# A change to a kernel

A Trainium2 kernel in raw Bass. Each change is traced through the code before it is run; then its result is given, and at the end why.

## The inputs

From the reference program:

~~~python
kernel_name = 'mk_xattn_ffn_d1_seqx_r8_d59c8d'
~~~

The reference program's inputs, by name, type and shape:

~~~text
x: float32 [64, 64, 256]
ctx_1024: float32 [64, 64, 128]
fside_BxSx2_0: float32 [64, 64, 2]
L0_xattn_Wq: float32 [256, 256]
L0_xattn_Wkv: float32 [128, 512]
L0_xattn_Wout: float32 [256, 256]
L0_xattn_bout: float32 [256]
L0_ffn_Wg: float32 [8, 256]
L0_ffn_W1: float32 [8, 176, 256]
L0_ffn_W2: float32 [8, 176, 256]
L0_ffn_W3: float32 [8, 256, 176]
~~~

## The kernel

This version passes the check below. Parts that the changes do not touch are left out, as marked.

~~~python
import math
from contextlib import ExitStack
import numpy as np
import concourse.bass as bass
from concourse import mybir
P = 128
ALU = mybir.AluOpType
ACT = mybir.ActivationFunctionType
F32 = mybir.dt.float32
BF16 = mybir.dt.bfloat16
I32 = mybir.dt.int32
U32 = mybir.dt.uint32
AX_X = mybir.AxisListType.X
MAGIC = 1.5 * 2.0 ** 23
EPS = 1e-5
class Turn:
    def __init__(self, i, c, u=2):
        self.i, self.c, self.u = i, c, u
    def plus(self, d):
        return Turn(self.i, self.c + d, self.u)
    def times(self, m, d=0):
        return self.i * (self.u * m) + (self.c * m + d)
    @property
    def n(self):
        return self.times(1)
    def slot(self, ring):
        return self.c % ring
    def round(self, ring):
        return self.i * (self.u // ring) + self.c // ring
    @property
    def par(self):
        return self.slot(2)
    @property
    def half(self):
        return self.round(2)
    def within(self, end):
        return not isinstance(self.i, int) or 0 <= self.n < end
def xattn_ffn_kernel(nc, x, ctx_in, pos, Wq, Wkv, Wout, bout, Wg, W1, W2, W3, out):
    B, N, D = x.shape
    CD = ctx_in.shape[2]
    E, H, _ = W1.shape
    TOKENS = B * N
    T = TOKENS // P
    KC = D // P
    HEADS, HD = 32, 8
    GH = 8
    G = HEADS // GH
    GW = GH * HD
    SCALE = float(np.float32(1.0) / np.sqrt(np.float32(HD)))
    HA = 96
    HB = H - HA
    OVER = HA - HB
    RC = TOKENS + P
    NBLK = 2 * TOKENS // P + E - 1
    SPARE = E - 1
    RW = D + 1
    NOWHERE = 1 << 20
    assert N == 64 and P == 2 * N and T % 2 == 0 and NBLK % 4 == 3 and CD == P and D == 2 * P
    x_rows = x.rearrange("b n d -> (b n) d")
# ... lines 60 to 62 left out
    routed = nc.dram_tensor("routed_rows", (E * RC + SPARE * P, RW), F32, kind="Internal").ap()
    results = nc.dram_tensor("result_rows", (2 * TOKENS, D), F32, kind="Internal").ap()
    with ExitStack() as es:
        def sb(name, shape, dt=F32):
            return es.enter_context(nc.sbuf_tensor(name, shape, dt))
        def sem(name):
            return es.enter_context(nc.semaphore(name))
        banks = [es.enter_context(nc.psum_tensor(f"bank{n}", [P, 512], F32)) for n in range(8)]
        ps_l, ps_pt, ps_qk, ps_vo, ps_nd, ps_tr = banks[0:2], banks[2:4], banks[4], banks[5], banks[6], banks[7]
        xres = sb("xres", [P, T, D])
        ctx_sb = sb("ctx_sb", [P, 2, CD])
        xn = sb("xn", [P, 2, D])
        stats = sb("stats", [P, 2, 6])
        mv1 = sb("mv1", [P, 2, 2])
        rstd1 = sb("rstd1", [P, 2])
        mv2 = sb("mv2", [P, 2, 2])
        rstd2 = sb("rstd2", [P, 2])
# ... lines 80 to 85 left out
        rot = sb("rot", [P, 512])
        kT = sb("kT", [P, 2, G, N])
        qbd = sb("qbd", [P, 2, G, P])
        km = sb("km", [P, 2, G, GH, N])
        vst = sb("vst", [P, 2, 2 * HEADS // 2, 32])
        rowmax = sb("rowmax", [P, 2, GH])
        shifted = sb("shifted", [P, 2, 512])
# ... lines 93 to 96 left out
        xs = sb("xs", [P, 2, 2, RW])
        x2T = sb("x2T", [P, D])
        top8 = sb("top8", [P, 8])
        idx8 = sb("idx8", [P, 8], U32)
        idxf = sb("idxf", [P, 2])
        onehot = sb("onehot", [P, 2, E])
        chosen = sb("chosen", [P, E], BF16)
        seen = sb("seen", [P, E], BF16)
        place = sb("place", [P, E])
        place2 = sb("place2", [P, 2, E])
        slotf = sb("slotf", [P, 2])
        slots = sb("slots", [P, 2, 2], I32)
        topv = sb("topv", [P, T, 2])
        ident = sb("ident", [P, P])
        tri = sb("tri", [P, P], BF16)
        ones_bf = sb("ones_bf", [P, P], BF16)
# ... lines 113 to 115 left out
        bout_sb = sb("bout_sb", [P, D])
# ... lines 117 to 123 left out
        region = sb("region", [P, E])
# ... lines 125 to 134 left out
        wgT = sb("wgT", [P, KC, E])
# ... lines 136 to 156 left out
        RB = 4
# ... lines 158 to 170 left out
        in_tile = [sem("in_even"), sem("in_odd")]
# ... lines 172 to 179 left out
        stats1_done, mv1_done, rstd1_done, xn_done, xb_done = (
            sem(s) for s in ("stats1_done", "mv1_done", "rstd1_done", "xn_done", "xb_done"))
        eps1_done, eps2_done = sem("eps1_done"), sem("eps2_done")
        xT_done, xT_sb, qk_done, v_done, v_sb = (sem(s) for s in ("xT_done", "xT_sb", "qk_done", "v_done", "v_sb"))
        rope_done, rot_done = sem("rope_done"), sem("rot_done")
        kT_done, kT_sb, qT_done, qT_sb, km_done = (sem(s) for s in ("kT_done", "kT_sb", "qT_done", "qT_sb", "km_done"))
        l_done, max_done, shift_done, exp_done, pt_done, pt_sb, pv_done = (
            sem(s) for s in ("l_done", "max_done", "shift_done", "exp_done", "pt_done", "pt_sb", "pv_done"))
        rden_done, norm_done, out_done, x1_done = (sem(s) for s in ("rden_done", "norm_done", "out_done", "x1_done"))
        stats2_done, mv2_done, rstd2_done, x2n_done = (
            sem(s) for s in ("stats2_done", "mv2_done", "rstd2_done", "x2n_done"))
        x2T_done, x2T_sb, gate_done, top_done, rank_done, rank_read, slot_done = (
            sem(s) for s in ("x2T_done", "x2T_sb", "gate_done", "top_done", "rank_done", "rank_read", "slot_done"))
        route_step = sem("route_step")
        chosen_done = sem("chosen_done")
        scattered = [sem("scattered_even"), sem("scattered_odd")]
# ... lines 196 to 208 left out
        N_POOL_CONST, N_DVE_CONST, N_W = 9, 13, 6
        NWT = E * KC * 2 + E
# ... lines 211 to 234 left out
        def apart(eng):
            eng.sem_inc(waits_over, 1)
        def wait_past(eng, semaphore, value):
            if not (isinstance(value, int) and value <= 0):
                eng.wait_ge(semaphore, value)
        def pipeline(eng, body):
            def do(stage, t, *args):
                if t.within(T):
                    stage(t, *args)
            for c in range(-3, 3):
                body(do, Turn(0, c))
            with eng.Fori(1, (T - 4) // 2) as i:
                body(do, Turn(i, 1))
                body(do, Turn(i, 2))
            for c in range(T - 3, T + 2):
                body(do, Turn(0, c))
        def blocks(eng, body, before, after, prepare=None):
            def do(stage, b):
                if b.within(NBLK):
                    stage(b)
            for c in range(-before, 7):
                body(do, Turn(0, c, 4))
            with eng.Fori(1, (NBLK - 7) // 4) as i:
                if prepare:
                    prepare(i)
                for c in range(3, 7):
                    body(do, Turn(i, c, 4))
            for c in range(NBLK - 4, NBLK + after):
                body(do, Turn(0, c, 4))
        def upto(value):
            return min(value, T) if isinstance(value, int) else value
        @block.sync
        def _(sp):
            def load_tile(t):
                wait_past(sp, xn_done, t.n - 1)
                apart(sp)
                wait_past(sp, xT_done, t.n - 1)
                apart(sp)
                sp.dma_start(xres[:, bass.ds(t.n, 1), :].rearrange("p a d -> p (a d)"),
                             x_rows[bass.ds(t.times(P), P), :]).then_inc(in_tile[t.par], 16)
                sp.dma_start(ctx_sb[:, t.par, :], ctx_rows[bass.ds(t.times(P), P), :]).then_inc(in_tile[t.par], 16)
            load_tile(Turn(0, 0))
            sp.dma_start(wkv_raw[:], Wkv).then_inc(w_in, 16)
# ... lines 278 to 325 left out
        def _(pool):
# ... lines 327 to 355 left out
            def rstd_of_x1(t):
                pool.wait_ge(mv2_done, t.n + 1)
                wait_past(pool, rstd2_done, t.n)
                apart(pool)
                nc.gpsimd.tensor_scalar(var_eps2[:], mv2[:, t.par, 1:2], EPS, None, ALU.add).then_inc(eps2_done, 1)
                pool.wait_ge(eps2_done, t.n + 1)
                wait_past(pool, x2n_done, t.times(3))
                nc.gpsimd.tensor_tensor(rstd2[:, t.par:t.par + 1], var_eps2[:], minus_half[:], ALU.pow)\
                    .then_inc(rstd2_done, 1)
            def add_bias(t):
                pool.wait_ge(w_in, 16 * N_W)
                pool.wait_ge(xn_done, t.n + 1)
                xt = xres[:, bass.ds(t.n, 1), :].rearrange("p a d -> p (a d)")
                nc.gpsimd.tensor_tensor(xt, xt, bout_sb[:], ALU.add).then_inc(xb_done, 1)
            def rotate(t):
                pool.wait_ge(rope_done, t.n + 1)
                wait_past(pool, qT_done, t.n)
                nc.gpsimd.tensor_tensor(rot[:], rope_a[:], rope_b[:], ALU.add).then_inc(rot_done, 1)
            def mask_keys(t):
                pool.wait_ge(kT_sb, t.n + 1)
                wait_past(pool, l_done, t.times(G, -G))
                for g in range(G):
                    nc.gpsimd.tensor_tensor(km[:, t.par, g], kT[:, t.par, g].unsqueeze(1).broadcast_to([P, GH, N]),
                                            mask[:].unsqueeze(2).broadcast_to([P, GH, N]), ALU.mult)\
                        .then_inc(km_done, 1)
            def scatter(t):
                pool.wait_ge(slot_done, t.n + 1)
                apart(pool)
                for k in range(2):
                    nc.gpsimd.indirect_dma_start(
                        routed[:, :], bass.IndirectOffsetOnAxis(ap=slots[:, t.par, k:k + 1], axis=0),
                        xs[:, t.par, k, :], None).then_inc(scattered[t.par], 16)
            pool.wait_ge(dve_const, N_DVE_CONST)
            def body(do, t):
                do(mask_keys, t.plus(1))
                do(scatter, t.plus(-3))
                do(rotate, t.plus(2))
                do(rstd_of_x, t.plus(3))
                do(add_bias, t.plus(2))
                do(rstd_of_x1, t.plus(-1))
            pipeline(pool, body)
            scatter(Turn(0, T - 1))
            def take_dest(b):
                pool.wait_ge(blk_in[b.slot(RB)], b.round(RB) * 16 + 16)
                wait_past(pool, y_out[b.slot(RB)], b.round(RB) * 16)
                apart(pool)
                nc.gpsimd.tensor_copy(blk_dest[:, b.slot(RB):b.slot(RB) + 1], xb[:, b.slot(RB), D:RW])\
                    .then_inc(dest_done, 1)
# ... lines 404 to 414 left out
            def ffn_body(do, b):
                do(take_dest, b)
                do(store_block, b.plus(-2))
            blocks(pool, ffn_body, 0, 2)
        @block.vector
        def _(dve):
            V = nc.vector
            def stats_of_x(t):
                dve.wait_ge(in_tile[t.par], t.half * 32 + 32)
                wait_past(dve, mv1_done, t.n)
                apart(dve)
                V.bn_stats(stats[:, 0, :], xres[:, bass.ds(t.n, 1), :].rearrange("p a d -> p (a d)"))\
                    .then_inc(stats1_done, 1)
                dve.wait_ge(stats1_done, t.n + 1)
                wait_past(dve, xn_done, t.n - 1)
                apart(dve)
                V.bn_aggr(mv1[:, t.par, :], stats[:, 0, :]).then_inc(mv1_done, 1)
            def normalise_x(t):
                dve.wait_ge(rstd1_done, t.n + 1)
                wait_past(dve, xT_done, t.n - 1)
                V.tensor_scalar(xn[:, t.par, :], xres[:, bass.ds(t.n, 1), :].rearrange("p a d -> p (a d)"),
                                mv1[:, t.par, 0:1], rstd1[:, t.par:t.par + 1], ALU.subtract, ALU.mult)\
                    .then_inc(xn_done, 1)
            def rope(t):
                dve.wait_ge(qk_done, t.n + 1)
                wait_past(dve, rot_done, t.n)
                cos = cos_t[:, bass.ds(t.n, 1), :].rearrange("p a c -> p (a c)")
                V.tensor_tensor(rope_a[:].rearrange("p (s c) -> p s c", c=4),
                                ps_qk[:].rearrange("p (s c) -> p s c", c=4),
                                cos.unsqueeze(1).broadcast_to([P, P, 4]), ALU.mult)
                for i in range(2):
                    sn = sin_t[:, bass.ds(t.n, 1), i, :].rearrange("p a c -> p (a c)")
                    o = rope_b[:].rearrange("p (s i h c) -> p s i h c", s=2 * G, i=2, c=4)[:, :, i]
                    q = ps_qk[:].rearrange("p (s i h c) -> p s i h c", s=2 * G, i=2, c=4)[:, :, 1 - i]
                    ins = V.tensor_tensor(o, q, sn.unsqueeze(1).unsqueeze(1).broadcast_to([P, 2 * G, GH, 4]), ALU.mult)
                ins.then_inc(rope_done, 1)
            def shift(t, g):
                l = ps_l[g % 2][:].rearrange("p (h k) -> p h k", k=N)
                dve.wait_ge(l_done, t.times(G, g + 1))
                wait_past(dve, shift_done, t.times(G, g - 1))
                V.tensor_reduce(rowmax[:, g % 2, :], l, AX_X, ALU.max).then_inc(max_done, 1)
                dve.wait_ge(max_done, t.times(G, g + 1))
                wait_past(dve, exp_done, t.times(G, g - 1))
                V.tensor_tensor(shifted[:, g % 2, :].rearrange("p (h k) -> p h k", k=N), l,
                                rowmax[:, g % 2, :].unsqueeze(2).broadcast_to([P, GH, N]), ALU.subtract)\
                    .then_inc(shift_done, 1)
            def normalise_attn(t):
                dve.wait_ge(pv_done, t.times(2, 2))
                wait_past(dve, norm_done, t.n)
                V.reciprocal(rden[:], ps_nd[:, D:2 * D]).then_inc(rden_done, 1)
                dve.wait_ge(rden_done, t.n + 1)
                wait_past(dve, out_done, t.n)
                V.tensor_tensor(attnT[:], ps_nd[:, 0:D], rden[:], ALU.mult).then_inc(norm_done, 1)
            def residual(t):
                xt = xres[:, bass.ds(t.n, 1), :].rearrange("p a d -> p (a d)")
                dve.wait_ge(out_done, t.n + 1)
                dve.wait_ge(xb_done, t.n + 1)
                V.tensor_tensor(xt, ps_vo[:, 0:D], xt, ALU.add).then_inc(x1_done, 1)
                dve.wait_ge(x1_done, t.n + 1)
                wait_past(dve, mv2_done, t.n)
                apart(dve)
                V.bn_stats(stats[:, 1, :], xt).then_inc(stats2_done, 1)
                dve.wait_ge(stats2_done, t.n + 1)
                wait_past(dve, x2n_done, t.times(3))
                apart(dve)
                V.bn_aggr(mv2[:, t.par, :], stats[:, 1, :]).then_inc(mv2_done, 1)
            def normalise_x1(t):
                xt = xres[:, bass.ds(t.n, 1), :].rearrange("p a d -> p (a d)")
                dve.wait_ge(rstd2_done, t.n + 1)
                wait_past(dve, scattered[t.par], t.half * 32)
                wait_past(dve, x2T_done, t.n)
                for k in range(2):
                    V.tensor_scalar(xs[:, t.par, k, 0:D], xt, mv2[:, t.par, 0:1], rstd2[:, t.par:t.par + 1],
                                    ALU.subtract, ALU.mult).then_inc(x2n_done, 1)
                V.tensor_copy(xs[:, t.par, :, D:RW],
                              dest[:, bass.ds(t.n, 1), :].rearrange("p a k -> p (a k)").unsqueeze(2))\
                    .then_inc(x2n_done, 1)
            def choose(t):
                scores = ps_tr[:, 0:E]
                dve.wait_ge(gate_done, t.n + 1)
                wait_past(dve, slot_done, t.n)
                apart(dve)
                V.max(top8[:], scores).then_inc(route_step, 1)
                dve.wait_ge(route_step, t.times(6, 1))
                apart(dve)
                V.max_index(idx8[:], top8[:], scores).then_inc(route_step, 1)
                V.tensor_copy(topv[:, bass.ds(t.n, 1), :].rearrange("p a k -> p (a k)"), top8[:, 0:2])
                dve.wait_ge(route_step, t.times(6, 2))
                V.tensor_copy(idxf[:], idx8[:, 0:2]).then_inc(route_step, 1)
                dve.wait_ge(route_step, t.times(6, 3))
                V.tensor_tensor(onehot[:], iota_e[:].unsqueeze(1).broadcast_to([P, 2, E]),
                                idxf[:].unsqueeze(2).broadcast_to([P, 2, E]), ALU.is_equal).then_inc(route_step, 1)
                dve.wait_ge(route_step, t.times(6, 4))
                wait_past(dve, rank_done, t.n)
                V.tensor_tensor(chosen[:], onehot[:, 0, :], onehot[:, 1, :], ALU.add).then_inc(top_done, 1)
            def allot(t):
                dve.wait_ge(rank_done, t.n + 1)
                wait_past(dve, chosen_done, t.n)
                V.tensor_tensor(place[:], ps_tr[:, E:2 * E], region[:], ALU.add).then_inc(rank_read, 1)
                V.tensor_tensor(seen[:], seen[:], chosen[:], ALU.add).then_inc(chosen_done, 1)
                dve.wait_ge(rank_read, t.n + 1)
                V.tensor_tensor(place2[:], onehot[:], place[:].unsqueeze(1).broadcast_to([P, 2, E]), ALU.mult)\
                    .then_inc(route_step, 1)
                dve.wait_ge(route_step, t.times(6, 5))
                V.tensor_reduce(slotf[:], place2[:], AX_X, ALU.add).then_inc(route_step, 1)
                dve.wait_ge(route_step, t.times(6, 6))
                V.tensor_copy(slots[:, t.par, :], slotf[:]).then_inc(slot_done, 1)
            steps = [0]
            def step(ins):
                steps[0] += 1
                ins.then_inc(dve_step, 1)
                dve.wait_ge(dve_step, steps[0])
# ... lines 527 to 558 left out
            V.tensor_scalar(af, af, 3.1415925, -3.1415925, ALU.min, ALU.max).then_inc(rope_tables, 1)
            dve.wait_ge(rope_tables, 4)
            def body(do, t):
                do(normalise_x1, t.plus(-2))
                do(shift, t, 1)
                do(normalise_attn, t.plus(-1))
                do(shift, t, 2)
                do(stats_of_x, t.plus(3))
                do(rope, t.plus(2))
                do(shift, t, 3)
                do(choose, t.plus(-2))
                do(normalise_x, t.plus(3))
                do(residual, t.plus(-1))
                do(shift, t.plus(1), 0)
                do(allot, t.plus(-2))
            pipeline(dve, body)
            dve.wait_ge(cnt_done, 1)
            tabs = [0]
            def tab(ins):
                tabs[0] += 1
                ins.then_inc(tab_step, 1)
                dve.wait_ge(tab_step, tabs[0])
# ... lines 581 to 619 left out
            def copy_y(b):
                dve.wait_ge(y_done, b.n + 1)
                wait_past(dve, y_out[b.slot(RB)], b.round(RB) * 16)
                V.tensor_copy(y_sb[:, b.slot(RB), :], ps_y[b.par][:, 0:D]).then_inc(y_copied, 1)
# ... lines 624 to 645 left out
        def _(act):
            S = nc.scalar
# ... lines 648 to 658 left out
                                           ps_vo[64 * o:64 * o + 64, D:2 * D].rearrange(
                                               "p (j q d) -> p j q d", q=2, d=HD)[:, :, q], ACT.Copy)
                ins.then_inc(v_sb, 1)
            def copy_kT(t):
                act.wait_ge(kT_done, t.n + 1)
                wait_past(act, km_done, t.times(G, -G))
                for b in range(2):
                    ins = S.activation(kT[64 * b:64 * b + 64, t.par], ps_tr[0:64, :].rearrange(
                        "p (g b k) -> p g b k", g=G, b=2)[:, :, b], ACT.Copy)
                ins.then_inc(kT_sb, 1)
            def copy_qT(t):
                act.wait_ge(qT_done, t.n + 1)
                wait_past(act, l_done, t.times(G, -G))
                for b in range(2):
                    ins = S.activation(qbd[64 * b:64 * b + 64, t.par, :, 64 * b:64 * b + 64], ps_tr[0:64, :].rearrange(
                        "p (g b k) -> p g b k", g=G, b=2)[:, :, b], ACT.Copy)
                ins.then_inc(qT_sb, 1)
            def exponential(t, g):
                act.wait_ge(shift_done, t.times(G, g + 1))
                wait_past(act, pt_done, t.times(G, g - 1))
                S.activation(expd[:, g % 2, :], shifted[:, g % 2, :], ACT.Exp, scale=SCALE).then_inc(exp_done, 1)
            def copy_pT(t, g):
                act.wait_ge(pt_done, t.times(G, g + 1))
                wait_past(act, pv_done, t.times(2, g // 2 - 1))
                S.activation(pT[:, g, :], ps_pt[g % 2][:], ACT.Copy).then_inc(pt_sb, 1)
            def copy_x2T(t):
                act.wait_ge(x2T_done, t.n + 1)
                wait_past(act, gate_done, t.n)
                S.activation(x2T[:], ps_tr[:, 0:D], ACT.Copy).then_inc(x2T_sb, 1)
# ... lines 688 to 695 left out
                .then_inc(wg_sb, 1)
            act.wait_ge(dve_const, N_DVE_CONST)
            def body(do, t):
                do(copy_kT, t.plus(1))
                do(exponential, t, 1)
                do(copy_xT, t.plus(2))
                do(copy_pT, t, 0)
                do(copy_qT, t.plus(1))
                do(exponential, t, 2)
                do(copy_v, t.plus(1))
                do(copy_pT, t, 1)
                do(copy_x2T, t.plus(-2))
                do(exponential, t, 3)
                do(copy_pT, t, 2)
                do(exponential, t.plus(1), 0)
                do(copy_pT, t, 3)
            pipeline(act, body)
            for n in range(0, NWT, 2):
                act.wait_ge(wt_done, n + 1)
# ... lines 715 to 726 left out
            def ffn_body(do, b):
                do(silu, b)
                do(copy_xbT, b.plus(1))
# ... lines 730 to 738 left out
        def _(pe):
            M = nc.tensor
            def transpose_x(t):
                pe.wait_ge(xn_done, t.n + 1)
                pe.wait_ge(in_tile[t.par], t.half * 32 + 32)
                wait_past(pe, kT_sb, t.n)
                for c in range(KC):
                    M.transpose(ps_tr[:, c * P:(c + 1) * P], xn[:, t.par, c * P:(c + 1) * P], ident[:])
                M.transpose(ps_tr[:, D:D + P], ctx_sb[:, t.par, :], ident[:]).then_inc(xT_done, 1)
# ... lines 748 to 759 left out
                        ins = M.matmul(ps_vo[64 * o:64 * o + 64, D + b * P:D + (b + 1) * P],
                                       xT[:, t.par, D + 64 * b:D + 64 * b + 64], wv_p[:, o, :], start=True, stop=True)
                ins.then_inc(v_done, 1)
            def transpose_rot(first, done):
                apart(pe)
                for g in range(G):
                    ins = M.transpose(ps_tr[0:GW, g * P:(g + 1) * P], rot[:, first + g * GW:first + (g + 1) * GW],
                                      ident[:])
                ins.then_inc(done, 1)
            def transpose_k(t):
                pe.wait_ge(rot_done, t.n + 1)
                wait_past(pe, qT_sb, t.n)
                wait_past(pe, rank_read, t.n - 3)
                transpose_rot(D, kT_done)
            def transpose_q(t):
                pe.wait_ge(kT_sb, t.n + 1)
                pe.wait_ge(xT_sb, upto(t.n + 2))
                transpose_rot(0, qT_done)
            def logits(t, g):
                pe.wait_ge(km_done, t.times(G, g + 1))
                if g == 0:
                    pe.wait_ge(qT_sb, t.n + 1)
                wait_past(pe, shift_done, t.times(G, g - 1))
                M.matmul(ps_l[g % 2][:], qbd[:, t.par, g, :], km[:, t.par, g].rearrange("p h k -> p (h k)"),
                         start=True, stop=True).then_inc(l_done, 1)
# ... lines 785 to 808 left out
            def project_out(t):
                pe.wait_ge(norm_done, t.n + 1)
                pe.wait_ge(v_sb, upto(t.n + 3))
                for c in range(KC):
                    ins = M.matmul(ps_vo[:, 0:D], attnT[:, c * P:(c + 1) * P], wout_sb[:, c, :],
                                   start=(c == 0), stop=(c == KC - 1))
                ins.then_inc(out_done, 1)
            def transpose_x1(t):
                pe.wait_ge(x2n_done, t.times(3, 3))
                pe.wait_ge(qT_sb, upto(t.n + 4))
                wait_past(pe, rank_read, t.n)
                for c in range(KC):
                    ins = M.transpose(ps_tr[:, c * P:(c + 1) * P], xs[:, t.par, 0, c * P:(c + 1) * P], ident[:])
                ins.then_inc(x2T_done, 1)
            def score(t):
                pe.wait_ge(x2T_sb, t.n + 1)
                for c in range(KC):
                    ins = M.matmul(ps_tr[:, 0:E], x2T[:, c * P:(c + 1) * P], wgT[:, c, :],
                                   start=(c == 0), stop=(c == KC - 1))
                ins.then_inc(gate_done, 1)
            def rank(t):
                pe.wait_ge(top_done, t.n + 1)
                wait_past(pe, chosen_done, t.n)
                M.matmul(ps_tr[:, E:2 * E], tri[:], chosen[:], start=True, stop=False)
                M.matmul(ps_tr[:, E:2 * E], ones_bf[:], seen[:], start=False, stop=True).then_inc(rank_done, 1)
            pe.wait_ge(pool_const, N_POOL_CONST)
            pe.wait_ge(w_in, 16 * N_W)
            for c in range(KC):
# ... lines 837 to 839 left out
            pe.wait_ge(dve_const, N_DVE_CONST)
            def body(do, t):
                do(logits, t, 2)
                do(transpose_k, t.plus(1))
                do(transpose_p, t, 0)
                do(transpose_x, t.plus(2))
                do(attend, t.plus(-1), 1)
                do(logits, t, 3)
                do(transpose_q, t.plus(1))
                do(transpose_p, t, 1)
                do(project_v, t.plus(1))
                do(project_qk, t.plus(2))
                do(transpose_x1, t.plus(-2))
                do(logits, t.plus(1), 0)
                do(transpose_p, t, 2)
                do(attend, t, 0)
                do(score, t.plus(-2))
                do(project_out, t.plus(-1))
                do(logits, t.plus(1), 1)
                do(transpose_p, t, 3)
                do(rank, t.plus(-2))
            pipeline(pe, body)
            pe.wait_ge(chosen_done, T)
            pe.wait_ge(x1_done, T)
# ... lines 864 to 895 left out
            def load_experts(i):
                pe.load(ahead, exp_i[0:1, bass.ds(i * RB, 2 * RB)])
                experts[:] = [pe.snap(r, min_val=0, max_val=E - 1) for r in ahead]
# ... lines 899 to 936 left out
_INS = ['x', 'ctx_1024', 'fside_BxSx2_0', 'L0_xattn_Wq', 'L0_xattn_Wkv', 'L0_xattn_Wout', 'L0_xattn_bout',
        'L0_ffn_Wg', 'L0_ffn_W1', 'L0_ffn_W2', 'L0_ffn_W3']
def kernel(**inputs):
# ... lines 940 to 945 left out
    for name in _INS:
        a = _np.ascontiguousarray(inputs[name])
        arrays[f"in_{name}_dram"] = a
        args.append(nc.dram_tensor(f"in_{name}_dram", a.shape, _mybir.dt.from_np(a.dtype), kind="ExternalInput").ap())
    args.append(nc.dram_tensor("out_0_dram", (64, 64, 256), _mybir.dt.float32, kind="ExternalOutput").ap())
# ... lines 951 to 954 left out
~~~

## The check

Each version is built for the chip and then run in the instruction-level simulator with its race detector on. The run must end, and the outputs must be finite and agree with the reference within bounds. A version can fail by a data race, a semaphore race, a deadlock, NaN or inf, wrong values, a read of memory that it has not written, or a refusal by the build. The simulator fills memory that was never written with NaN and refuses most reads of bytes that still belong to an earlier tile. The race detector takes semaphore waits and drains, with what follows from them, as order. Queue order serves between TensorE's matmuls and transposes, except in the row-tile case below; on another engine it does not order a compute instruction's write after an earlier compute instruction's read, whatever the distance. It also counts as data races, when nothing orders them, two engines on one PSUM bank and 32-partition quadrant, reads included; two matmuls from different row tiles of one tiling mode into one bank and quadrant; and two Pool instructions in which different Q7 cores both read or both write the same 16 partitions, the cores being counted from each operand's start partition. A wait on an engine's compute instruction covers its earlier compute instructions. Most reads of SBUF or PSUM bytes last written under another tensor's name are refused, padding included.

## Change 1, to the kernel above

~~~diff
--- before.py
+++ after.py
@@ -98,13 +98,11 @@
         x2T = sb("x2T", [P, D])
         top8 = sb("top8", [P, 8])
         idx8 = sb("idx8", [P, 8], U32)
-        idxf = sb("idxf", [P, 2])
         onehot = sb("onehot", [P, 2, E])
         chosen = sb("chosen", [P, E], BF16)
         seen = sb("seen", [P, E], BF16)
         place = sb("place", [P, E])
         place2 = sb("place2", [P, 2, E])
-        slotf = sb("slotf", [P, 2])
         slots = sb("slots", [P, 2, 2], I32)
         topv = sb("topv", [P, T, 2])
         ident = sb("ident", [P, P])
@@ -188,6 +186,7 @@
         rden_done, norm_done, out_done, x1_done = (sem(s) for s in ("rden_done", "norm_done", "out_done", "x1_done"))
         stats2_done, mv2_done, rstd2_done, x2n_done = (
             sem(s) for s in ("stats2_done", "mv2_done", "rstd2_done", "x2n_done"))
+        x2c_done = sem("x2c_done")
         x2T_done, x2T_sb, gate_done, top_done, rank_done, rank_read, slot_done = (
             sem(s) for s in ("x2T_done", "x2T_sb", "gate_done", "top_done", "rank_done", "rank_read", "slot_done"))
         route_step = sem("route_step")
@@ -241,12 +240,12 @@
             def do(stage, t, *args):
                 if t.within(T):
                     stage(t, *args)
-            for c in range(-3, 3):
+            for c in range(-4, 5):
                 body(do, Turn(0, c))
-            with eng.Fori(1, (T - 4) // 2) as i:
+            with eng.Fori(2, (T - 6) // 2) as i:
                 body(do, Turn(i, 1))
                 body(do, Turn(i, 2))
-            for c in range(T - 3, T + 2):
+            for c in range(T - 5, T + 3):
                 body(do, Turn(0, c))
         def blocks(eng, body, before, after, prepare=None):
             def do(stage, b):
@@ -359,9 +358,16 @@
                 apart(pool)
                 nc.gpsimd.tensor_scalar(var_eps2[:], mv2[:, t.par, 1:2], EPS, None, ALU.add).then_inc(eps2_done, 1)
                 pool.wait_ge(eps2_done, t.n + 1)
-                wait_past(pool, x2n_done, t.times(3))
+                wait_past(pool, x2n_done, t.times(2))
                 nc.gpsimd.tensor_tensor(rstd2[:, t.par:t.par + 1], var_eps2[:], minus_half[:], ALU.pow)\
                     .then_inc(rstd2_done, 1)
+            def normalise_x(t):
+                pool.wait_ge(rstd1_done, t.n + 1)
+                wait_past(pool, xT_done, t.n - 1)
+                apart(pool)
+                nc.gpsimd.tensor_scalar(xn[:, t.par, :], xres[:, bass.ds(t.n, 1), :].rearrange("p a d -> p (a d)"),
+                                        mv1[:, t.par, 0:1], rstd1[:, t.par:t.par + 1], ALU.subtract, ALU.mult)\
+                    .then_inc(xn_done, 1)
             def add_bias(t):
                 pool.wait_ge(w_in, 16 * N_W)
                 pool.wait_ge(xn_done, t.n + 1)
@@ -371,15 +377,16 @@
                 pool.wait_ge(rope_done, t.n + 1)
                 wait_past(pool, qT_done, t.n)
                 nc.gpsimd.tensor_tensor(rot[:], rope_a[:], rope_b[:], ALU.add).then_inc(rot_done, 1)
-            def mask_keys(t):
+            def mask_keys(t, first):
                 pool.wait_ge(kT_sb, t.n + 1)
                 wait_past(pool, l_done, t.times(G, -G))
-                for g in range(G):
+                for g in range(first, first + 2):
                     nc.gpsimd.tensor_tensor(km[:, t.par, g], kT[:, t.par, g].unsqueeze(1).broadcast_to([P, GH, N]),
                                             mask[:].unsqueeze(2).broadcast_to([P, GH, N]), ALU.mult)\
                         .then_inc(km_done, 1)
             def scatter(t):
                 pool.wait_ge(slot_done, t.n + 1)
+                pool.wait_ge(x2c_done, t.n + 1)
                 apart(pool)
                 for k in range(2):
                     nc.gpsimd.indirect_dma_start(
@@ -387,14 +394,15 @@
                         xs[:, t.par, k, :], None).then_inc(scattered[t.par], 16)
             pool.wait_ge(dve_const, N_DVE_CONST)
             def body(do, t):
-                do(mask_keys, t.plus(1))
+                do(mask_keys, t.plus(1), 0)
+                do(rstd_of_x1, t.plus(-2))
+                do(mask_keys, t.plus(1), 2)
+                do(rotate, t.plus(2))
+                do(rstd_of_x, t.plus(4))
+                do(normalise_x, t.plus(4))
+                do(add_bias, t.plus(4))
                 do(scatter, t.plus(-3))
-                do(rotate, t.plus(2))
-                do(rstd_of_x, t.plus(3))
-                do(add_bias, t.plus(2))
-                do(rstd_of_x1, t.plus(-1))
             pipeline(pool, body)
-            scatter(Turn(0, T - 1))
             def take_dest(b):
                 pool.wait_ge(blk_in[b.slot(RB)], b.round(RB) * 16 + 16)
                 wait_past(pool, y_out[b.slot(RB)], b.round(RB) * 16)
@@ -425,16 +433,11 @@
                 apart(dve)
                 V.bn_stats(stats[:, 0, :], xres[:, bass.ds(t.n, 1), :].rearrange("p a d -> p (a d)"))\
                     .then_inc(stats1_done, 1)
+            def mean_of_x(t):
                 dve.wait_ge(stats1_done, t.n + 1)
                 wait_past(dve, xn_done, t.n - 1)
                 apart(dve)
                 V.bn_aggr(mv1[:, t.par, :], stats[:, 0, :]).then_inc(mv1_done, 1)
-            def normalise_x(t):
-                dve.wait_ge(rstd1_done, t.n + 1)
-                wait_past(dve, xT_done, t.n - 1)
-                V.tensor_scalar(xn[:, t.par, :], xres[:, bass.ds(t.n, 1), :].rearrange("p a d -> p (a d)"),
-                                mv1[:, t.par, 0:1], rstd1[:, t.par:t.par + 1], ALU.subtract, ALU.mult)\
-                    .then_inc(xn_done, 1)
             def rope(t):
                 dve.wait_ge(qk_done, t.n + 1)
                 wait_past(dve, rot_done, t.n)
@@ -448,77 +451,82 @@
                     q = ps_qk[:].rearrange("p (s i h c) -> p s i h c", s=2 * G, i=2, c=4)[:, :, 1 - i]
                     ins = V.tensor_tensor(o, q, sn.unsqueeze(1).unsqueeze(1).broadcast_to([P, 2 * G, GH, 4]), ALU.mult)
                 ins.then_inc(rope_done, 1)
-            def shift(t, g):
-                l = ps_l[g % 2][:].rearrange("p (h k) -> p h k", k=N)
+            def grouped_logits(g):
+                return ps_l[g % 2][:].rearrange("p (h k) -> p h k", k=N)
+            def peak(t, g):
                 dve.wait_ge(l_done, t.times(G, g + 1))
                 wait_past(dve, shift_done, t.times(G, g - 1))
-                V.tensor_reduce(rowmax[:, g % 2, :], l, AX_X, ALU.max).then_inc(max_done, 1)
+                V.tensor_reduce(rowmax[:, g % 2, :], grouped_logits(g), AX_X, ALU.max).then_inc(max_done, 1)
+            def shift(t, g):
                 dve.wait_ge(max_done, t.times(G, g + 1))
                 wait_past(dve, exp_done, t.times(G, g - 1))
-                V.tensor_tensor(shifted[:, g % 2, :].rearrange("p (h k) -> p h k", k=N), l,
+                V.tensor_tensor(shifted[:, g % 2, :].rearrange("p (h k) -> p h k", k=N), grouped_logits(g),
                                 rowmax[:, g % 2, :].unsqueeze(2).broadcast_to([P, GH, N]), ALU.subtract)\
                     .then_inc(shift_done, 1)
-            def normalise_attn(t):
+            def invert_sums(t):
                 dve.wait_ge(pv_done, t.times(2, 2))
                 wait_past(dve, norm_done, t.n)
                 V.reciprocal(rden[:], ps_nd[:, D:2 * D]).then_inc(rden_done, 1)
+            def normalise_attn(t):
                 dve.wait_ge(rden_done, t.n + 1)
                 wait_past(dve, out_done, t.n)
                 V.tensor_tensor(attnT[:], ps_nd[:, 0:D], rden[:], ALU.mult).then_inc(norm_done, 1)
+            def row(t):
+                return xres[:, bass.ds(t.n, 1), :].rearrange("p a d -> p (a d)")
             def residual(t):
-                xt = xres[:, bass.ds(t.n, 1), :].rearrange("p a d -> p (a d)")
                 dve.wait_ge(out_done, t.n + 1)
                 dve.wait_ge(xb_done, t.n + 1)
-                V.tensor_tensor(xt, ps_vo[:, 0:D], xt, ALU.add).then_inc(x1_done, 1)
+                V.tensor_tensor(row(t), ps_vo[:, 0:D], row(t), ALU.add).then_inc(x1_done, 1)
+            def stats_of_x1(t):
                 dve.wait_ge(x1_done, t.n + 1)
                 wait_past(dve, mv2_done, t.n)
                 apart(dve)
-                V.bn_stats(stats[:, 1, :], xt).then_inc(stats2_done, 1)
+                V.bn_stats(stats[:, 1, :], row(t)).then_inc(stats2_done, 1)
+            def mean_of_x1(t):
                 dve.wait_ge(stats2_done, t.n + 1)
-                wait_past(dve, x2n_done, t.times(3))
+                wait_past(dve, x2n_done, t.times(2))
                 apart(dve)
                 V.bn_aggr(mv2[:, t.par, :], stats[:, 1, :]).then_inc(mv2_done, 1)
             def normalise_x1(t):
-                xt = xres[:, bass.ds(t.n, 1), :].rearrange("p a d -> p (a d)")
                 dve.wait_ge(rstd2_done, t.n + 1)
                 wait_past(dve, scattered[t.par], t.half * 32)
                 wait_past(dve, x2T_done, t.n)
-                for k in range(2):
-                    V.tensor_scalar(xs[:, t.par, k, 0:D], xt, mv2[:, t.par, 0:1], rstd2[:, t.par:t.par + 1],
-                                    ALU.subtract, ALU.mult).then_inc(x2n_done, 1)
+                V.tensor_scalar(xs[:, t.par, 0, 0:D], row(t), mv2[:, t.par, 0:1], rstd2[:, t.par:t.par + 1],
+                                ALU.subtract, ALU.mult).then_inc(x2n_done, 1)
                 V.tensor_copy(xs[:, t.par, :, D:RW],
                               dest[:, bass.ds(t.n, 1), :].rearrange("p a k -> p (a k)").unsqueeze(2))\
                     .then_inc(x2n_done, 1)
-            def choose(t):
-                scores = ps_tr[:, 0:E]
+            def best_scores(t):
                 dve.wait_ge(gate_done, t.n + 1)
                 wait_past(dve, slot_done, t.n)
                 apart(dve)
-                V.max(top8[:], scores).then_inc(route_step, 1)
-                dve.wait_ge(route_step, t.times(6, 1))
+                V.max(top8[:], ps_vo[:, 0:E]).then_inc(route_step, 1)
+            def best_experts(t):
+                dve.wait_ge(route_step, t.times(4, 1))
                 apart(dve)
-                V.max_index(idx8[:], top8[:], scores).then_inc(route_step, 1)
+                V.max_index(idx8[:], top8[:], ps_vo[:, 0:E]).then_inc(route_step, 1)
                 V.tensor_copy(topv[:, bass.ds(t.n, 1), :].rearrange("p a k -> p (a k)"), top8[:, 0:2])
-                dve.wait_ge(route_step, t.times(6, 2))
-                V.tensor_copy(idxf[:], idx8[:, 0:2]).then_inc(route_step, 1)
-                dve.wait_ge(route_step, t.times(6, 3))
+            def mark_choices(t):
+                dve.wait_ge(route_step, t.times(4, 2))
                 V.tensor_tensor(onehot[:], iota_e[:].unsqueeze(1).broadcast_to([P, 2, E]),
-                                idxf[:].unsqueeze(2).broadcast_to([P, 2, E]), ALU.is_equal).then_inc(route_step, 1)
-                dve.wait_ge(route_step, t.times(6, 4))
+                                idx8[:, 0:2].unsqueeze(2).broadcast_to([P, 2, E]), ALU.is_equal).then_inc(route_step, 1)
+            def join_choices(t):
+                dve.wait_ge(route_step, t.times(4, 3))
                 wait_past(dve, rank_done, t.n)
                 V.tensor_tensor(chosen[:], onehot[:, 0, :], onehot[:, 1, :], ALU.add).then_inc(top_done, 1)
-            def allot(t):
+            def place_tokens(t):
                 dve.wait_ge(rank_done, t.n + 1)
                 wait_past(dve, chosen_done, t.n)
-                V.tensor_tensor(place[:], ps_tr[:, E:2 * E], region[:], ALU.add).then_inc(rank_read, 1)
+                V.tensor_tensor(place[:], ps_vo[:, E:2 * E], region[:], ALU.add).then_inc(rank_read, 1)
                 V.tensor_tensor(seen[:], seen[:], chosen[:], ALU.add).then_inc(chosen_done, 1)
+            def select_places(t):
                 dve.wait_ge(rank_read, t.n + 1)
                 V.tensor_tensor(place2[:], onehot[:], place[:].unsqueeze(1).broadcast_to([P, 2, E]), ALU.mult)\
                     .then_inc(route_step, 1)
-                dve.wait_ge(route_step, t.times(6, 5))
-                V.tensor_reduce(slotf[:], place2[:], AX_X, ALU.add).then_inc(route_step, 1)
-                dve.wait_ge(route_step, t.times(6, 6))
-                V.tensor_copy(slots[:, t.par, :], slotf[:]).then_inc(slot_done, 1)
+            def set_slots(t):
+                dve.wait_ge(route_step, t.times(4, 4))
+                with nc.allow_low_precision(reason="sums of one row number and zeros"):
+                    V.tensor_reduce(slots[:, t.par, :], place2[:], AX_X, ALU.add).then_inc(slot_done, 1)
             steps = [0]
             def step(ins):
                 steps[0] += 1
@@ -559,18 +567,30 @@
             V.tensor_scalar(af, af, 3.1415925, -3.1415925, ALU.min, ALU.max).then_inc(rope_tables, 1)
             dve.wait_ge(rope_tables, 4)
             def body(do, t):
+                do(peak, t, 1)
+                do(residual, t.plus(-2))
+                do(shift, t, 1)
+                do(stats_of_x1, t.plus(-2))
+                do(rope, t.plus(2))
+                do(mean_of_x1, t.plus(-2))
+                do(peak, t, 2)
+                do(shift, t, 2)
+                do(invert_sums, t.plus(-1))
                 do(normalise_x1, t.plus(-2))
-                do(shift, t, 1)
                 do(normalise_attn, t.plus(-1))
-                do(shift, t, 2)
-                do(stats_of_x, t.plus(3))
-                do(rope, t.plus(2))
+                do(peak, t, 3)
+                do(best_scores, t.plus(-3))
                 do(shift, t, 3)
-                do(choose, t.plus(-2))
-                do(normalise_x, t.plus(3))
-                do(residual, t.plus(-1))
+                do(best_experts, t.plus(-3))
+                do(stats_of_x, t.plus(4))
+                do(mark_choices, t.plus(-3))
+                do(mean_of_x, t.plus(4))
+                do(join_choices, t.plus(-3))
+                do(peak, t.plus(1), 0)
+                do(place_tokens, t.plus(-3))
                 do(shift, t.plus(1), 0)
-                do(allot, t.plus(-2))
+                do(select_places, t.plus(-3))
+                do(set_slots, t.plus(-3))
             pipeline(dve, body)
             dve.wait_ge(cnt_done, 1)
             tabs = [0]
@@ -659,19 +679,24 @@
                                            ps_vo[64 * o:64 * o + 64, D:2 * D].rearrange(
                                                "p (j q d) -> p j q d", q=2, d=HD)[:, :, q], ACT.Copy)
                 ins.then_inc(v_sb, 1)
+            def transposed_halves(first):
+                for o in range(2):
+                    for b in range(2):
+                        yield o, b, ps_tr[64 * o:64 * o + 64, first:first + D].rearrange(
+                            "p (g b k) -> p g b k", g=G // 2, b=2)[:, :, b]
             def copy_kT(t):
                 act.wait_ge(kT_done, t.n + 1)
                 wait_past(act, km_done, t.times(G, -G))
-                for b in range(2):
-                    ins = S.activation(kT[64 * b:64 * b + 64, t.par], ps_tr[0:64, :].rearrange(
-                        "p (g b k) -> p g b k", g=G, b=2)[:, :, b], ACT.Copy)
+                for o, b, ps in transposed_halves(0):
+                    ins = S.activation(kT[64 * b:64 * b + 64, t.par].rearrange("p (g o) k -> p g o k", o=2)[:, :, o],
+                                       ps, ACT.Copy)
                 ins.then_inc(kT_sb, 1)
             def copy_qT(t):
                 act.wait_ge(qT_done, t.n + 1)
                 wait_past(act, l_done, t.times(G, -G))
-                for b in range(2):
-                    ins = S.activation(qbd[64 * b:64 * b + 64, t.par, :, 64 * b:64 * b + 64], ps_tr[0:64, :].rearrange(
-                        "p (g b k) -> p g b k", g=G, b=2)[:, :, b], ACT.Copy)
+                for o, b, ps in transposed_halves(D):
+                    ins = S.activation(qbd[64 * b:64 * b + 64, t.par, :, 64 * b:64 * b + 64].rearrange(
+                        "p (g o) k -> p g o k", o=2)[:, :, o], ps, ACT.Copy)
                 ins.then_inc(qT_sb, 1)
             def exponential(t, g):
                 act.wait_ge(shift_done, t.times(G, g + 1))
@@ -681,6 +706,10 @@
                 act.wait_ge(pt_done, t.times(G, g + 1))
                 wait_past(act, pv_done, t.times(2, g // 2 - 1))
                 S.activation(pT[:, g, :], ps_pt[g % 2][:], ACT.Copy).then_inc(pt_sb, 1)
+            def copy_x1n(t):
+                act.wait_ge(x2n_done, t.times(2, 1))
+                wait_past(act, scattered[t.par], t.half * 32)
+                S.activation(xs[:, t.par, 1, 0:D], xs[:, t.par, 0, 0:D], ACT.Copy).then_inc(x2c_done, 1)
             def copy_x2T(t):
                 act.wait_ge(x2T_done, t.n + 1)
                 wait_past(act, gate_done, t.n)
@@ -696,19 +725,20 @@
                 .then_inc(wg_sb, 1)
             act.wait_ge(dve_const, N_DVE_CONST)
             def body(do, t):
+                do(copy_pT, t, 0)
                 do(copy_kT, t.plus(1))
+                do(copy_qT, t.plus(1))
                 do(exponential, t, 1)
-                do(copy_xT, t.plus(2))
-                do(copy_pT, t, 0)
-                do(copy_qT, t.plus(1))
+                do(copy_pT, t, 1)
+                do(copy_v, t.plus(1))
                 do(exponential, t, 2)
-                do(copy_v, t.plus(1))
-                do(copy_pT, t, 1)
+                do(copy_xT, t.plus(3))
+                do(copy_pT, t, 2)
+                do(copy_x1n, t.plus(-2))
+                do(exponential, t, 3)
                 do(copy_x2T, t.plus(-2))
-                do(exponential, t, 3)
-                do(copy_pT, t, 2)
+                do(copy_pT, t, 3)
                 do(exponential, t.plus(1), 0)
-                do(copy_pT, t, 3)
             pipeline(act, body)
             for n in range(0, NWT, 2):
                 act.wait_ge(wt_done, n + 1)
@@ -741,7 +771,7 @@
             def transpose_x(t):
                 pe.wait_ge(xn_done, t.n + 1)
                 pe.wait_ge(in_tile[t.par], t.half * 32 + 32)
-                wait_past(pe, kT_sb, t.n)
+                wait_past(pe, qT_sb, t.n - 1)
                 for c in range(KC):
                     M.transpose(ps_tr[:, c * P:(c + 1) * P], xn[:, t.par, c * P:(c + 1) * P], ident[:])
                 M.transpose(ps_tr[:, D:D + P], ctx_sb[:, t.par, :], ident[:]).then_inc(xT_done, 1)
@@ -760,21 +790,15 @@
                         ins = M.matmul(ps_vo[64 * o:64 * o + 64, D + b * P:D + (b + 1) * P],
                                        xT[:, t.par, D + 64 * b:D + 64 * b + 64], wv_p[:, o, :], start=True, stop=True)
                 ins.then_inc(v_done, 1)
-            def transpose_rot(first, done):
-                apart(pe)
-                for g in range(G):
-                    ins = M.transpose(ps_tr[0:GW, g * P:(g + 1) * P], rot[:, first + g * GW:first + (g + 1) * GW],
-                                      ident[:])
-                ins.then_inc(done, 1)
-            def transpose_k(t):
+            def transpose_kq(t):
                 pe.wait_ge(rot_done, t.n + 1)
-                wait_past(pe, qT_sb, t.n)
-                wait_past(pe, rank_read, t.n - 3)
-                transpose_rot(D, kT_done)
-            def transpose_q(t):
-                pe.wait_ge(kT_sb, t.n + 1)
                 pe.wait_ge(xT_sb, upto(t.n + 2))
-                transpose_rot(0, qT_done)
+                wait_past(pe, x2T_sb, t.n - 3)
+                for first, into, done in ((D, 0, kT_done), (0, D, qT_done)):
+                    for c in range(KC):
+                        ins = M.transpose(ps_tr[:, into + c * P:into + (c + 1) * P],
+                                          rot[:, first + c * P:first + (c + 1) * P], ident[:])
+                    ins.then_inc(done, 1)
             def logits(t, g):
                 pe.wait_ge(km_done, t.times(G, g + 1))
                 if g == 0:
@@ -809,28 +833,30 @@
             def project_out(t):
                 pe.wait_ge(norm_done, t.n + 1)
                 pe.wait_ge(v_sb, upto(t.n + 3))
+                wait_past(pe, rank_read, t.n - 1)
                 for c in range(KC):
                     ins = M.matmul(ps_vo[:, 0:D], attnT[:, c * P:(c + 1) * P], wout_sb[:, c, :],
                                    start=(c == 0), stop=(c == KC - 1))
                 ins.then_inc(out_done, 1)
             def transpose_x1(t):
-                pe.wait_ge(x2n_done, t.times(3, 3))
+                pe.wait_ge(x2n_done, t.times(2, 1))
                 pe.wait_ge(qT_sb, upto(t.n + 4))
-                wait_past(pe, rank_read, t.n)
+                pe.wait_ge(xT_sb, upto(t.n + 6))
                 for c in range(KC):
                     ins = M.transpose(ps_tr[:, c * P:(c + 1) * P], xs[:, t.par, 0, c * P:(c + 1) * P], ident[:])
                 ins.then_inc(x2T_done, 1)
             def score(t):
                 pe.wait_ge(x2T_sb, t.n + 1)
+                pe.wait_ge(x1_done, upto(t.n + 2))
                 for c in range(KC):
-                    ins = M.matmul(ps_tr[:, 0:E], x2T[:, c * P:(c + 1) * P], wgT[:, c, :],
+                    ins = M.matmul(ps_vo[:, 0:E], x2T[:, c * P:(c + 1) * P], wgT[:, c, :],
                                    start=(c == 0), stop=(c == KC - 1))
                 ins.then_inc(gate_done, 1)
             def rank(t):
                 pe.wait_ge(top_done, t.n + 1)
                 wait_past(pe, chosen_done, t.n)
-                M.matmul(ps_tr[:, E:2 * E], tri[:], chosen[:], start=True, stop=False)
-                M.matmul(ps_tr[:, E:2 * E], ones_bf[:], seen[:], start=False, stop=True).then_inc(rank_done, 1)
+                M.matmul(ps_vo[:, E:2 * E], tri[:], chosen[:], start=True, stop=False)
+                M.matmul(ps_vo[:, E:2 * E], ones_bf[:], seen[:], start=False, stop=True).then_inc(rank_done, 1)
             pe.wait_ge(pool_const, N_POOL_CONST)
             pe.wait_ge(w_in, 16 * N_W)
             for c in range(KC):
@@ -840,24 +866,23 @@
             pe.wait_ge(dve_const, N_DVE_CONST)
             def body(do, t):
                 do(logits, t, 2)
-                do(transpose_k, t.plus(1))
                 do(transpose_p, t, 0)
-                do(transpose_x, t.plus(2))
+                do(transpose_kq, t.plus(1))
                 do(attend, t.plus(-1), 1)
                 do(logits, t, 3)
-                do(transpose_q, t.plus(1))
                 do(transpose_p, t, 1)
                 do(project_v, t.plus(1))
-                do(project_qk, t.plus(2))
-                do(transpose_x1, t.plus(-2))
+                do(transpose_x, t.plus(3))
+                do(score, t.plus(-3))
                 do(logits, t.plus(1), 0)
                 do(transpose_p, t, 2)
                 do(attend, t, 0)
-                do(score, t.plus(-2))
-                do(project_out, t.plus(-1))
+                do(transpose_x1, t.plus(-2))
+                do(rank, t.plus(-3))
                 do(logits, t.plus(1), 1)
                 do(transpose_p, t, 3)
-                do(rank, t.plus(-2))
+                do(project_qk, t.plus(3))
+                do(project_out, t.plus(-1))
             pipeline(pe, body)
             pe.wait_ge(chosen_done, T)
             pe.wait_ge(x1_done, T)
~~~

### Trace

Step 1. Inventory, in diff order.
- `idxf` and `slotf` leave SBUF; semaphore `x2c_done` arrives.
- `pipeline`: head `range(-4, 5)`, loop `Fori(2, (T - 6) // 2)`, tail `range(T - 5, T + 3)`.
- Pool: `rstd_of_x1` waits `times(2)`; `normalise_x` arrives (`xn`, `xres`, `mv1`, `rstd1`); `mask_keys` is split; `scatter` waits `x2c_done`; new order, and the trailing `scatter` is gone.
- Vector: stages are split; `normalise_x1` writes one half of `xs`; scores and ranks are read from `ps_vo` (bank5); `route_step` is 4 per tile; `slots` is written by a reduce; new order.
- Scalar: `copy_kT` and `copy_qT` read 128-partition halves of `ps_tr` (bank7); `copy_x1n` arrives; new order.
- Tensor: `transpose_x` waits `qT_sb`; `transpose_kq` replaces two stages; `score` and `rank` move to bank5; waits in `project_out` and `transpose_x1` change; new order.

Step 2. Trip counts. B*N = 4096, so T = 32. The head covers c = -4..4. The loop has i = 2..12 with c = 1, 2, so t runs from 5 to 26. The tail covers 27..34. Every trip appears once. The lowest offset is -3 and 34-3 = 31, so the last scatter falls inside the pipeline; the highest is +4 and -4+4 = 0. This replaces `scatter(Turn(0, T - 1))` exactly.

Step 3. `route_step` values. Per tile the increments are `best_scores` 1, `best_experts` 2, `mark_choices` 3, `select_places` 4. The waits are `times(4, 1)` to `times(4, 4)`, and `select_places` precedes the next tile's `best_scores`. For tile 3 the values are 13, 14, 15, 16. The count agrees.

Step 4. `x2n_done` now gets two increments per tile. `transpose_x1` waits 2t+1, which is the `tensor_scalar` result, and it reads only half 0. `copy_x1n` waits the same value and writes half 1 columns 0:D, while the vector copy writes column D of both halves; the bytes are disjoint. `scatter` waits `slot_done`, a later vector instruction that covers the `tensor_copy`, and `x2c_done`. Both halves are covered.

Step 5. Does `normalise_x` on Pool have operands it may use? `xn`, `xres`, `mv1` and `rstd1` are all SBUF. `rstd1` comes from the same engine, and `pool.wait_ge(rstd1_done, t.n + 1)` orders it. `mv1` is covered through `rstd_of_x`, whose body is left out. `wait_past(pool, xT_done, t.n - 1)` protects the slot of `xn`. No fault is visible here.

Step 6. Indices. `idx8` is U32 and `iota_e` F32 in the `is_equal`; the Trainium skill says the Vector engine converts elements to fp32, which is exact for small indices. The reduce to I32 of one row number below 2^24 plus zeros is exact too, under `allow_low_precision`. SBUF shrinks.

Step 7. Bank7, inside `transpose_kq`. For tile 0 (trip c = -1) the first pair of transposes writes columns 0:256 and ends with `ins.then_inc(done, 1)` on `kT_done`. The second pair immediately writes columns 256:512 of the same `ps_tr`. Is there a wait between the pairs? The only waits are `rot_done`, `xT_sb` and `x2T_sb`, all before the first pair. The removed `transpose_q` had `pe.wait_ge(kT_sb, t.n + 1)`, and nothing takes its place.
The reader `copy_kT` starts on `act.wait_ge(kT_done, t.n + 1)` and `km_done`, then reads `ps_tr[64*o:64*o+64, 0:256]`. `kT_done` reaches t+1 after the first pair only. ScalarE therefore reads bank7 on all four quadrants while TensorE writes bank7 on all four quadrants, with no order between them. Different columns do not help: the Trainium skill on PSUM says a different address in the same bank and quadrant still collides and raises `PSUM_COLLISION`.
Could another ScalarE wait order it? The preceding `copy_pT(t, 0)` waits `pt_done` of transposes issued before `transpose_kq`, and at c = -1 it does not run at all. `qT_done` is awaited only in `copy_qT`, after `copy_kT`. Nothing closes the gap, on any trip from tile 0 to tile 31.

Step 8. Other bank7 pairs. `transpose_x(c+3)` waits `qT_sb` ≥ c+2, which is `copy_qT(c+1)`. `transpose_x1(c-2)` waits `xT_sb` ≥ c+4, which is `copy_xT(c+3)`. `transpose_kq(c+1)` waits `x2T_sb` ≥ c-2, which is `copy_x2T(c-3)` of the previous trip. These three are ordered.

Step 9. Bank5, middle trip c = 10. TensorE issues `project_v(11)`, then `transpose_x(13)`, then `score(7)`. `copy_v(11)` on ScalarE reads `ps_vo[..., D:2 * D]` in all quadrants. Does `score(7)` wait for it? It waits `x2T_sb` ≥ 8, given by ScalarE in trip 9, and `x1_done` ≥ 9, which is `residual(8)`. `transpose_x(13)` waits `qT_sb` ≥ 12, given by `copy_qT(11)`, which precedes `copy_v(11)` on ScalarE. So `v_sb` ≥ 12 is implied by none of them. The wait `v_sb` ≥ t.n+3 sits in `project_out(9)`, later on the queue. The hidden waits of `project_v` stand before its own write and cannot order the later read of it. This is a second unordered pair, from trip 3 on. The read by `best_scores(7)` next to `copy_v(11)` looks equally open, since its waits carry only `gate_done` and earlier vector work.

Step 10. Remaining bank5 pairs. `project_out(c-1)` waits `rank_read` ≥ c-2, which is `place_tokens(c-3)`, so reads of ranks and scores are finished before it. `rank` waits `top_done`, so `best_experts` has finished reading. Its two matmuls are adjacent, so no foreign `start=True` splits the group.

Step 11. Can a circular wait come before the race? At trip c, `transpose_kq(c+1)` needs `rotate(c+1)` of trip c-1, `copy_kT(c+1)` needs only it and old `km_done`, and `mask_keys(c+1)` follows. `transpose_x1(c-2)` needs vector stages that depend on `logits(c, 2)`, first on the TensorE list, and on Pool's `rstd_of_x1(c-2)`, which follows `mean_of_x1(c-2)`. `rank(c-3)` needs `join_choices`, which depends on `logits(c, 3)` and `score(c-3)`, both earlier on TensorE. No cycle appears in the printed lines; `attend`, `transpose_p`, `project_qk` and `copy_xT` are partly left out and not judged.

Step 12. Weighing. The bank7 conflict between the query transposes and `copy_kT` is met first, already at trip -1, and no wait orders it on any schedule. The bank5 conflicts come from trip 3 on. Columns are disjoint, so plain values would not reveal it, but the detector counts two engines on one bank and quadrant. The forecast is a data race on PSUM.

Verdict before the run: it fails with a data race (chance of passing: 4 in 100).

### Result

The version failed with a data race.

~~~text
PsumBankConflict: PSUM bank conflict (core 0): Activation READ(bank7) and the earlier PE WRITE(bank7) both use PSUM bank 7, partitions 0-31, and nothing orders them: the earlier instruction is PE instruction #18 and engine Activation is only synchronized with PE instructions through #16.
Prior Instruction I-3774 :  PE Matmult out=[dt.float32@bank7_set+384:[[512, 128], [1, 128]]] in=[dt.float32@ident_set:[[128, 128], [1, 128]], dt.float32@rot_set+128:[[512, 128], [1, 128]]] start_tensor_calc=True stop_tensor_calc=True is_transpose=True tile_size=(128, 128) tile_position=(0, 0)  update:S[qT_done]++1
Current Instruction I-2887 : ACT Activation wait:S[kT_done]>=1 out=[dt.float32@kT_set:[[512, 64], [128, 2], [1, 64]]] in=[dt.float32@bank7_set:[[512, 64], [128, 2], [1, 64]], 0, 1, 0] func=ActivationFunctionType.Copy 
~~~

## Trying a fix

Step 7: Activation's bank7 read waits `kT_done`>=1, reaching PE #16, while PE #18 writes under `qT_done`; `copy_kT` must await `qT_done`. Step 9's bank5 pairs need `v_sb` before `score`. In trip 34, `score(31)` also lacks `rank_read` for `place_tokens(30)`; both waits go there.

~~~diff
--- before.py
+++ after.py
@@ -686,5 +686,5 @@
                             "p (g b k) -> p g b k", g=G // 2, b=2)[:, :, b]
             def copy_kT(t):
-                act.wait_ge(kT_done, t.n + 1)
+                act.wait_ge(qT_done, t.n + 1)
                 wait_past(act, km_done, t.times(G, -G))
                 for o, b, ps in transposed_halves(0):
@@ -849,4 +849,6 @@
                 pe.wait_ge(x2T_sb, t.n + 1)
                 pe.wait_ge(x1_done, upto(t.n + 2))
+                pe.wait_ge(v_sb, upto(t.n + 5))
+                wait_past(pe, rank_read, t.n)
                 for c in range(KC):
                     ins = M.matmul(ps_vo[:, 0:E], x2T[:, c * P:(c + 1) * P], wgT[:, c, :],
~~~

`copy_kT` now starts after all four transposes. At trip c, `score(c-3)` waits for `copy_v(c+1)`, whose producers precede it on every printed queue, and for `place_tokens(c-4)` of the previous trip; `upto` caps the count at 32. `best_scores` inherits the order through `gate_done`. No circular wait appears. The remaining risk is a left-out wait of `project_v`, `attend` or `copy_xT` that no longer fits the new order, or a further bank pair hidden until now. Chance of passing: 77 in 100.

The patched version passed the check.

The run passed, so the simulator found no race with these three waits; the patched version was not run on a chip. The patch cures the bank7 fault and gives up the overlap of key copy and query transposes. "`copy_kT` must await `qT_done`" is too strong: `pe.wait_ge(kT_sb, t.n + 1)` between the pairs would also order them. `kT_done` keeps no printed waiter. The two waits in `score` were not tested alone, so neither is proven needed.

## Why change 1 failed

The deciding rule is stated in the check and on the Trainium skill's PSUM page: two engines on one bank and 32-partition quadrant conflict, even in disjoint columns. Before the change, `pe.wait_ge(kT_sb, t.n + 1)` in `transpose_q` held the query transposes until the key copy had finished.

A chip is at risk too. By that page an overlap raises `PSUM_COLLISION`, the run ends with status 1004, and colliding reads mostly return wrong data.

The trace in hindsight. The forecast of a data race was right, and step 7 decided it.

Step 7's clause "`qT_done` is awaited only in `copy_qT`" holds for ScalarE but not for the whole kernel: on Pool, `rotate` has `wait_past(pool, qT_done, t.n)` too. That wait concerns earlier tiles, so the finding stands.

Step 9's `copy_v(11)` against `score(7)` is likely, not shown by a run; the bodies of `project_v` and `copy_v` are partly left out. The patched version adds `pe.wait_ge(v_sb, upto(t.n + 5))`, which is 12 for tile 7.

Step 10 omitted trip 34: `score(31)` follows `place_tokens(30)` of trip 33, where no `project_out` runs, so no printed wait covers that read (likely, not shown by a run). The patched version's `wait_past(pe, rank_read, t.n)` covers it.

The failing run stopped at bank7 and the passing one had both added waits, so neither shows whether the bank5 pairs would have raced without them. The pass bears out step 11 as far as it goes: no deadlock arose, even with the added waits.

To carry over. When two stages that fill one PSUM bank are merged and a wait between them disappears, check that every write of the merged group is ordered before or after the read by another engine on the same bank and quadrant, disjoint columns or not: either the reader's semaphore rises after the last write, or the later writes wait for the reader.
